# A change to a kernel

A Trainium2 kernel in raw Bass. Each change is traced through the code before it is run; then its result is given, and at the end why.

## The inputs

From the reference program:

~~~python
kernel_name = 'mk_vit_tower_d1_tok_img1024_r4_7aa954'
~~~

The reference program's inputs, by name, type and shape:

~~~text
x: float32 [64, 96, 96, 3]
L0_tok_W: float32 [768, 256]
L0_attn_latent_w: float32 [256, 72]
L0_attn_latent_b: float32 [72]
L0_attn_Wd_w: float32 [16, 256, 72]
L0_attn_Wd_b: float32 [16, 72]
L0_attn_out_w: float32 [1152, 256]
L0_attn_out_b: float32 [256]
L0_ffn_w_gate: float32 [1024, 256]
L0_ffn_w_up: float32 [1024, 256]
L0_ffn_w_down: float32 [256, 1024]
~~~

## The kernel

This version passes the check below. Parts that the changes do not touch are left out, as marked.

~~~python
from contextlib import ExitStack
import concourse.bass as bass
from concourse import mybir
ALU = mybir.AluOpType
ACT = mybir.ActivationFunctionType
AX = mybir.AxisListType
F32 = mybir.dt.float32
F32R = mybir.dt.float32r
F16 = mybir.dt.float16
BF16 = mybir.dt.bfloat16
I32 = mybir.dt.int32
P = 128
# ... lines 13 to 19 left out
C = 256
KC = C // P
H, L = 16, 72
I = 1024
# ... lines 24 to 29 left out
G = 8
# ... lines 31 to 34 left out
NJ = TOK // T8
REST = TOK - NJ * T8
PAIRS = G // 2
# ... lines 38 to 44 left out
def vit_tower(nc, x, consts, tok_w, lat_w, lat_b, wd_w, wd_b, out_w, out_b, w_gate, w_up, w_down, out):
    x_rows = x.rearrange("b (g p) w c -> (b g) (p w c)", p=PATCH)
    out_rows = out.rearrange("b (g w) c -> (b g) w c", w=GRID)
    with ExitStack() as whole:
        def sb(name, shape, dt, stack=whole):
            return stack.enter_context(nc.sbuf_tensor(name, shape, dt))
        def sem(name):
            return whole.enter_context(nc.semaphore(name))
        ps = whole.enter_context(nc.psum_tensor("ps", [P, 8, 512], F32))
# ... lines 54 to 57 left out
        h = sb("h", [P, TILES, C], F32)
# ... lines 59 to 65 left out
        ow_hi = sb("ow_hi", [P, LC, C], F16)
        ow_lo = sb("ow_lo", [P, LC, C], F16)
        wgT = sb("wgT", [P, KC, I], BF16)
        wuT = sb("wuT", [P, KC, I], BF16)
        wdT = sb("wdT", [P, NI, C], BF16)
# ... lines 71 to 79 left out
        ow = z[:, :, 0:C]
# ... lines 81 to 84 left out
        with ExitStack() as one:
# ... lines 86 to 89 left out
            tokw = sb("tokw", [P, FC, C], F32, one)
            tokw_hi = sb("tokw_hi", [P, FC, C], F32R, one)
            tokw_lo = sb("tokw_lo", [P, FC, C], F32R, one)
# ... lines 93 to 100 left out
            mv = sb("mv", [P, 2, 2], F32, one)
            std = sb("std", [P, 2], F32, one)
            rstd = sb("rstd", [P, 2], F32, one)
            xn = sb("xn", [P, 2, C], F32, one)
# ... lines 105 to 150 left out
            def since(t, n):
                return not isinstance(t, int) or t >= n
            def column(xnT, k, w):
                if isinstance(w, int) and w == 0:
                    k, w = k - 1, GRID
                view = xnT[:, :, k * P * GRID:(k + 1) * P * GRID].rearrange("p c (t w) -> p c t w", w=GRID)
                return view[:, :, :, bass.ds(w - 1, 1)].rearrange("p c t o -> p c (t o)")
# ... lines 158 to 167 left out
            def _(pool):
                for t in range(TILES):
# ... lines 170 to 173 left out
                    pool.tensor_scalar(xo[:, t % 2, :].rearrange("p (a r) -> p a r", r=RUN), xr[:, k % 2, :, w, :],
                                       1.0, None, ALU.mult).then_inc(x_ordered, 1)
            @block.scalar
            def _(act):
# ... lines 178 to 184 left out
                with nc.allow_non_contiguous_dma(reason="bias vectors"):
# ... lines 186 to 195 left out
                def step(k, w, u, has_last, has_tile, has_next):
# ... lines 197 to 199 left out
                    if has_tile:
                        act.wait_ge(embedded, t + 1)
                        nc.scalar.copy(h[:, bass.ds(BLOCKS * w + k, 1), :], ps[:, 4 + u:5 + u, 0:C]).then_inc(h_kept, 1)
                        act.wait_ge(mv_done, t + 1)
                        nc.scalar.activation(std[:, u:u + 1], mv[:, u, 1:2], ACT.Sqrt, bias=eps[:, 0:1]).then_inc(std_done, 1)
                    if has_last:
                        act.wait_ge(xn_transposed, t)
                        nc.scalar.copy(column(xnT_hi, k, w), ps[:, 7 - u, 0:C].rearrange("p (k t) -> p k t", k=KC)).then_inc(xn_hi, 1)
                act.wait_ge(memsets, 2)
                def weights(part):
# ... lines 210 to 213 left out
                    nc.scalar.activation(wq_hi[:, kc].rearrange("p c l h -> p (c l) h"), wd[:, kc].rearrange("p h m -> p m h"),
                                         ACT.Identity, scale=shrink[:, 0:1]).then_inc(w_hi_done, 1)
                    if kc == KC - 1:
                        nc.scalar.activation(lat_hi[:, :, :], lat[:, :, :], ACT.Identity, scale=shrink[:, 1:2]).then_inc(w_hi_done, 1)
                tower(act, lambda: x_high(0, 0), step, weights)
            @block.vector
            def _(dve):
# ... lines 221 to 228 left out
                dve.tensor_tensor(tokw_lo[:, :, :], tokw[:, :, :], tokw_hi[:, :, :].bitcast(F32), ALU.subtract).then_inc(tokw_split, 1)
                def x_low(t, u):
                    dve.wait_ge(x_hi, t + 1)
                    dve.tensor_tensor(xT_lo[:, u, :, :].rearrange("p (a c) t -> p a (c t)", a=2), ps[:, 2 * u:2 * u + 2, 0:3 * P],
                                      xT_hi[:, u, :, :].bitcast(F32).rearrange("p (a c) t -> p a (c t)", a=2), ALU.subtract).then_inc(x_split, 1)
                def step(k, w, u, has_last, has_tile, has_next):
# ... lines 235 to 237 left out
                    if has_tile:
                        tile = h[:, bass.ds(BLOCKS * w + k, 1), :].rearrange("p o c -> p (o c)")
# ... lines 240 to 244 left out
                        dve.bn_aggr(mv[:, u, :], stats[:, u, :]).then_inc(mv_done, 1)
                        dve.wait_ge(std_done, t + 1)
                        dve.reciprocal(rstd[:, u:u + 1], std[:, u:u + 1]).then_inc(rstd_done, 1)
# ... lines 248 to 250 left out
                        dve.tensor_scalar(xn[:, u, :], tile, mv[:, u, 0:1],
                                          rstd[:, u:u + 1], ALU.subtract, ALU.mult).then_inc(normed, 1)
                    if has_last:
                        dve.wait_ge(xn_hi, t)
                        dve.tensor_tensor(column(xnT_lo, k, w), ps[:, 7 - u, 0:C].rearrange("p (k t) -> p k t", k=KC),
                                          column(xnT_hi, k, w), ALU.subtract).then_inc(xn_split, 1)
                def ranges(part):
# ... lines 258 to 269 left out
                    dve.scalar_tensor_tensor(out=most[:, 0:2], in0=bias_most[:, :], scalar=1.0 / 16, in1=most[:, 0:2],
                                             op0=ALU.mult, op1=ALU.max).then_inc(prep, 1)
                    dve.wait_ge(most_turned, 1)
                    dve.tensor_reduce(most3[:, 0:1], ps[0:3, 7, C:C + P], AX.X, ALU.max).then_inc(prep, 1)
# ... lines 274 to 278 left out
                    dve.tensor_scalar(pow_diag[:, :], ident[0:3, 0:3], pow3[:, 0:1], None, ALU.mult).then_inc(prep, 1)
                    dve.wait_ge(pow_spread, 1)
                    dve.tensor_copy(grow[:, :], ps[:, 7, C + P:C + P + 3]).then_inc(prep, 1)
                    dve.wait_ge(prep, 13)
                    dve.reciprocal(shrink[:, :], grow[:, :]).then_inc(prep, 1)
                    dve.scalar_tensor_tensor(out=exp_scale[:, :], in0=grow[:, 0:1], scalar=0.25, in1=grow[:, 1:2],
                                             op0=ALU.mult, op1=ALU.mult).then_inc(prep, 1)
                    dve.tensor_tensor(out_scale[:, :], grow[:, 1:2], grow[:, 2:3], ALU.mult).then_inc(prep, 1)
                    dve.wait_ge(prep, 16)
                    dve.tensor_scalar(qbias[:, :], qbias[:, :], shrink[:, 0:1], None, ALU.mult).then_inc(prep, 1)
                    dve.tensor_scalar(kbias[:, :], kbias[:, :], shrink[0:L, 1:2], None, ALU.mult).then_inc(prep, 1)
                def weights(part):
# ... lines 291 to 295 left out
                    dve.scalar_tensor_tensor(out=wq_lo[:, kc].rearrange("p c l h -> p (c l) h"), in0=wd[:, kc].rearrange("p h m -> p m h"),
                                             scalar=shrink[:, 0:1], in1=wq_hi[:, kc].rearrange("p c l h -> p (c l) h"),
                                             op0=ALU.mult, op1=ALU.subtract).then_inc(w_split, 1)
                    if kc == KC - 1:
                        dve.wait_ge(w_hi_done, KC + 1)
                        dve.scalar_tensor_tensor(out=lat_lo[:, :, :], in0=lat[:, :, :], scalar=shrink[:, 1:2], in1=lat_hi[:, :, :],
                                                 op0=ALU.mult, op1=ALU.subtract).then_inc(w_split, 1)
# ... lines 303 to 305 left out
            def _(pe):
# ... lines 307 to 313 left out
                def step(k, w, u, has_last, has_tile, has_next):
# ... lines 315 to 317 left out
                    if has_tile:
# ... lines 319 to 321 left out
                        for c in range(FC):
                            for n, (a, wt) in enumerate(((xT_hi, tokw_hi), (xT_lo, tokw_hi), (xT_hi, tokw_lo))):
                                mm = pe.matmul(ps[:, 4 + u, 0:C], a[:, u, c, :], wt[:, c, :],
                                               start=(c == 0 and n == 0), stop=(c == FC - 1 and n == 2))
                        mm.then_inc(embedded, 1)
                    if has_last:
# ... lines 328 to 330 left out
                        for kc in range(KC):
                            mm = pe.transpose(ps[:, 7 - u, kc * P:(kc + 1) * P], xn[:, 1 - u, kc * P:(kc + 1) * P], ident[:, :])
# ... lines 333 to 336 left out
                def weights(part):
                    if part == 3:
                        pe.wait_ge(xn_split, GRID * 2)
                        pe.wait_ge(prep, 8)
                        pe.transpose(ps[0:3, 7, C:C + P], most[:, 0:3], ident[:, :]).then_inc(most_turned, 1)
                        pe.wait_ge(prep, 12)
                        pe.matmul(ps[:, 7, C + P:C + P + 3], ones[0:3, :], pow_diag[:, :], start=True, stop=True).then_inc(pow_spread, 1)
                        pe.wait_ge(prep, 13)
                tower(pe, lambda: None, step, weights)
        with ExitStack() as two:
# ... lines 347 to 429 left out
            def early(g, n):
                return isinstance(g, int) and g < n
# ... lines 432 to 473 left out
            def _(pe):
                def q_chunk(g, c, after_out):
# ... lines 476 to 485 left out
                    for kc in range(KC):
                        for high_w, xt in ((True, xnT_hi), (True, xnT_lo), (False, xnT_hi)):
# ... lines 488 to 491 left out
                            mm = pe.matmul(ps[0:m, Q_BANKS[c % 3], 0:GT], w, xt[:, kc, bass.ds(g * GT, GT)],
# ... lines 493 to 517 left out
                def turn(g, n):
# ... lines 519 to 528 left out
                    tiles = [NJ * G + q for q in range(PAIRS)] if n == 0 else \
                        [j * G + 2 * (n - 1) + b for b in range(2) for j in range(NJ)]
                    for q, t in enumerate(tiles):
# ... lines 532 to 608 left out
                for n in range(3):
                    pe.wait_ge(ternary_done, n + 1)
                    for b in range(2):
                        bank = ps[:, 2 + 2 * n + b, :].bitcast(BF16)
                        for q in range(8):
                            if n < 2:
                                src = ternary[n][:, q * C + b * P:q * C + (b + 1) * P]
# ... lines 616 to 621 left out
            def _(act):
                def q_high(g, c):
                    act.wait_ge(q_psum, QN * g + c + 1)
                    if c < LC:
                        if c == 0 and not early(g, 1):
                            act.wait_ge(q_moved, 16 * LC * g)
                        nc.scalar.activation(qp[:, c, 0, :], ps[:, Q_BANKS[c % 3], 0:GT], ACT.Identity, bias=qbias[:, c:c + 1]).then_inc(q_hi, 1)
                    else:
                        if not early(g, 1):
                            act.wait_ge(v_turned, g)
                        nc.scalar.activation(kst[:, :, 0:2, :],
                                             ps[0:L, Q_BANKS[c % 3], 0:GT].rearrange("p (i t) -> p i t", i=G).unsqueeze(2).to_broadcast([L, G, 2, TOK]),
                                             ACT.Identity, bias=kbias[:, 0:1]).then_inc(q_hi, 1)
# ... lines 635 to 648 left out
                def step(g, has_scores, has_values, has_out, has_q):
# ... lines 650 to 652 left out
                    def exp():
                        if has_scores:
                            act.wait_ge(less_top, g + 1)
                            nc.scalar.activation(e[:, :], e[:, :], ACT.Exp, scale=exp_scale[:, 0:1]).then_inc(exps, 1)
# ... lines 657 to 661 left out
                    for i in range(G):
# ... lines 663 to 665 left out
                        if early(g, 1) and i < 3:
                            part = slice(i * LC // 3, (i + 1) * LC // 3)
                            nc.scalar.activation(ow_hi[:, part, :], ow[:, part, :], ACT.Identity, scale=shrink[:, 2:3]).then_inc(ow_hi_done, 1)
# ... lines 669 to 679 left out
                    if has_scores:
# ... lines 681 to 684 left out
                        for n in range(NJ + 1):
                            _, m, w, tile = SEGS[n]
                            ins = nc.scalar.copy(ap[:, tile:tile + m, 0:3:2, 0:w],
                                                 seg(a, n).unsqueeze(2).to_broadcast([P, m, 2, w]))
                        ins.then_inc(share_hi, 1)
                    if has_out:
                        for m in (1, 0):
                            act.wait_ge(out_psum, 2 * (g - 2) + 2 - m)
                            nc.scalar.activation(outT[:, m, :].rearrange("p (w r) -> p w r", w=GRID)[:, :, bass.ds((g - 2) * (GT // GRID), GT // GRID)],
                                                 ps[:, m, 0:GT].rearrange("p (r w) -> p w r", w=GRID), ACT.Identity,
                                                 bias=obias[:, m:m + 1], scale=out_scale[:, 0:1]).then_inc(out_kept, 1)
# ... lines 696 to 698 left out
                def round_ffn():
# ... lines 700 to 704 left out
                    for n in range(3):
                        nc.scalar.activation(ffn[n], ffn[n], ACT.Identity, bias=magic[:, 0:1], scale=wscale[:, n:n + 1]).then_inc(w_rounded, 1)
# ... lines 707 to 712 left out
            def _(dve):
                def q_low(g, c):
                    dve.wait_ge(q_hi, QN * g + c + 1)
                    if c < LC:
                        dve.scalar_tensor_tensor(out=qp[:, c, 1, :], in0=ps[:, Q_BANKS[c % 3], 0:GT], scalar=qbias[:, c:c + 1],
                                                 in1=qp[:, c, 0, :], op0=ALU.add, op1=ALU.subtract).then_inc(q_lo, 1)
                    else:
                        dve.scalar_tensor_tensor(out=kst[:, :, 2, :], in0=ps[0:L, Q_BANKS[c % 3], 0:GT].rearrange("p (i t) -> p i t", i=G),
                                                 scalar=kbias[:, 0:1], in1=kst[:, :, 0, :],
                                                 op0=ALU.add, op1=ALU.subtract).then_inc(q_lo, 1)
                def tile_q(g):
# ... lines 724 to 726 left out
                    for part in range(2):
# ... lines 728 to 731 left out
                        ins = dve.tensor_copy(qt_rest[:, part, :, :].rearrange("l m (b h t) -> l (m b) h t", b=2, h=H),
                                              tokens[:, :, :, NJ * T8:TOK])
                    ins.then_inc(q_tiled, 1)
                def add_mask(g):
# ... lines 736 to 738 left out
                    for n in range(NJ):
                        _, m, w, _ = SEGS[n]
                        bank, col = ((3, 0), (3, 64), (2, 0), (2, 192))[n]
                        dve.tensor_tensor(seg(s, n), ps[:, bank, col:col + m * w].rearrange("p (m w) -> p m w", w=w),
                                          mask[:, 32 - w:32].unsqueeze(1).to_broadcast([P, m, w]), ALU.add)
                    for b in range(2):
                        half = slice(b * P // 2, (b + 1) * P // 2)
                        ins = dve.tensor_tensor(
                            seg(s, NJ)[half], ps[half, 3, 192:192 + 2 * TOK * PAIRS]
                            .rearrange("p (m b w) -> p m b w", b=2, w=TOK)[:, :, b, :],
                            mask[half, 32:68].unsqueeze(1).to_broadcast([P // 2, PAIRS, TOK]), ALU.add)
                    ins.then_inc(masked, 1)
                def take_top(g):
                    dve.wait_ge(masked, g + 1)
                    for n in range(NJ + 1):
                        _, m, w, tile = SEGS[n]
                        ins = dve.tensor_reduce(top[:, tile:tile + m], seg(s, n), AX.X, ALU.max)
                    ins.then_inc(top_done, 1)
                def totals(g):
                    dve.wait_ge(exps, g + 1)
                    for n in range(NJ + 1):
                        _, m, w, tile = SEGS[n]
                        ins = dve.tensor_reduce(total[:, tile:tile + m], seg(e, n), AX.X, ALU.add)
                    ins.then_inc(total_done, 1)
# ... lines 763 to 765 left out
                    dve.reciprocal(rtotal[:, :], total[:, :]).then_inc(rtotal_done, 1)
# ... lines 767 to 769 left out
                def z_part(g, i):
# ... lines 771 to 778 left out
                    elif i == 5:
                        dve.wait_ge(z_hi_done, 3 * (g - 1))
                        dve.tensor_tensor(z_lo[:, 0:ZD, :], z[:, 0:ZD, :], z_hi[:, 0:ZD, :], ALU.subtract).then_inc(z_lo_dve, 1)
                def step(g, has_scores, has_values, has_out, has_q):
                    def q(c):
                        if has_q:
                            q_low(g + 1, c)
                    if has_values:
                        aT_keep(g - 1, 1)
                    if has_scores:
                        add_mask(g)
                    q(0)
                    if has_scores:
                        take_top(g)
                    for i in range(G):
                        q(i + 1)
                        if early(g, 1) and i < 3:
                            part = slice(i * LC // 3, (i + 1) * LC // 3)
                            dve.wait_ge(ow_hi_done, i + 1)
                            dve.scalar_tensor_tensor(out=ow_lo[:, part, :], in0=ow[:, part, :], scalar=shrink[:, 2:3], in1=ow_hi[:, part, :],
                                                     op0=ALU.mult, op1=ALU.subtract).then_inc(ow_split, 1)
                        if has_out:
                            z_part(g, i)
                        if has_values and i == 1:
                            aT_keep(g - 1, 3)
                        if has_values and i == 3:
                            aT_keep(g - 1, 4)
                        if has_scores and i == 4:
                            totals(g)
                    q(LC)
                    if has_q:
                        tile_q(g + 1)
                    if has_scores:
                        dve.wait_ge(share_hi, g + 1)
                        for n in range(NJ + 1):
                            _, m, w, tile = SEGS[n]
                            ins = dve.tensor_tensor(ap[:, tile:tile + m, 1, 0:w], seg(a, n), ap[:, tile:tile + m, 0, 0:w], ALU.subtract)
                        ins.then_inc(share_lo, 1)
                def first():
                    dve.memset(ap[:, :, :, :], 0.0).then_inc(ap_zero, 1)
                    for c in range(QN):
                        q_low(0, c)
                    tile_q(0)
                pipeline(dve, step, first)
                dve.wait_ge(sums_spread, 1)
                dve.tensor_scalar(wmean[:, :], ps[:, 7, 0:3], 1.0 / (C * I), EPS, ALU.mult, ALU.max).then_inc(mean_steps, 1)
                dve.wait_ge(mean_steps, 1)
                dve.reciprocal(wscale[:, :], wmean[:, :]).then_inc(mean_steps, 1)
                dve.scalar_tensor_tensor(out=gu_scale[:, :], in0=wmean[:, 0:1], scalar=wmean[:, 0:1], in1=wmean[:, 1:2],
                                         op0=ALU.mult, op1=ALU.mult).then_inc(mean_steps, 1)
                dve.wait_ge(mean_steps, 3)
                dve.tensor_scalar(gu_scale[:, :], gu_scale[:, :], 127.0 ** -3, None, ALU.mult).then_inc(mean_steps, 1)
                for n in range(3):
                    dve.wait_ge(w_rounded, n + 1)
                    dve.tensor_scalar(ternary[n], ffn[n], MAGIC, 1.0, ALU.subtract, ALU.min).then_inc(w_clipped, 1)
                    dve.wait_ge(w_clipped, n + 1)
                    dve.tensor_scalar(ternary[n], ternary[n], -1.0, None, ALU.max).then_inc(ternary_done, 1)
                for n in range(3):
                    dve.wait_ge(ffn_turned, 2 * n + 2)
                    dst = (wgT[:, 1, :], wuT[:, 1, :], wdT[:, NI // 2:NI, :].rearrange("p n c -> p (n c)"))[n]
                    dve.tensor_copy(dst, ps[:, 3 + 2 * n, :].bitcast(BF16)).then_inc(ffn_kept_v, 1)
            @block.gpsimd
            def _(pool):
                def step(g, has_scores, has_values, has_out, has_q):
                    if has_scores:
                        pool.wait_ge(top_done, g + 1)
                        if not early(g, 1):
                            pool.wait_ge(shares, g)
                        for n in range(NJ + 1):
                            ins = pool.tensor_tensor(seg(e, n), seg(s, n), per_tile(top, n), ALU.subtract)
                        ins.then_inc(less_top, 1)
                    if has_out:
                        pool.wait_ge(z_hi_done, 3 * (g - 2) + 2)
                        pool.tensor_tensor(z_lo[:, ZD:LC, :], z[:, ZD:LC, :], z_hi[:, ZD:LC, :], ALU.subtract).then_inc(z_lo_pool, 1)
                    if has_scores:
                        pool.wait_ge(rtotal_done, g + 1)
                        if not early(g, 1):
                            pool.wait_ge(share_lo, g)
                        for n in range(NJ + 1):
                            ins = pool.tensor_tensor(seg(a, n), seg(e, n), per_tile(rtotal, n), ALU.mult)
                        ins.then_inc(shares, 1)
                pipeline(pool, step)
        with ExitStack() as three:
            outT_pair = sb("outT_pair", [P, KC, 2 * P], F32, three)
            stats = sb("stats3", [P, 2, 6], F32, three)
# ... lines 864 to 869 stand in the diff
            xsquare = sb("xsquare", [P, 2], F32, three)
            xinv = sb("xinv", [P, 2], F32, three)
            xscale = sb("xscale", [P, 2], F32, three)
            xround = sb("xround", [P, 2, C], F32, three)
            xq = sb("xq", [P, 2, C], BF16, three)
            xqT = sb("xqT", [P, 2, KC, P], BF16, three)
            relu = sb("relu", [P, I], F32, three)
            square = sb("square", [P, 2, I], F32, three)
            act_h = sb("act_h", [P, 2, I], F32, three)
            unit = sb("unit", [P, TILES], F32, three)
            hmax = sb("hmax", [P, 1], F32, three)
            habs = sb("habs", [P, 1], F32, three)
            hinv = sb("hinv", [P, 1], F32, three)
            hscale = sb("hscale", [P, 1], F32, three)
# ... lines 884 to 889 stand in the diff
            h_sum = sem("h_sum")
# ... lines 891 to 896 stand in the diff
            xq_turned = sem("xq_turned")
            xqT_done = sem("xqT_done")
            gate_psum = sem("gate_psum")
            relu_done = sem("relu_done")
            square_done = sem("square_done")
            up_psum = sem("up_psum")
            h_done = sem("h_done")
            scale_steps = sem("scale_steps")
            rounded = sem("rounded")
            hq_done = sem("hq_done")
# ... lines 907 to 916 stand in the diff
            def tower(eng, slot):
                for q in range(-2, 1):
                    for j in range(2):
                        slot(q, j, 2 * q + j)
                with eng.Fori(1, PAIRS3 - 2) as q:
                    for j in range(2):
                        slot(q, j, 2 * q + j)
                for q in range(PAIRS3 - 2, PAIRS3 + 1):
                    for j in range(2):
                        slot(q, j, 2 * q + j)
            def plain3(dve):
                dve.wait_ge(memsets, 3)
            @block.sync
            def _(sp):
                for w in range(GRID):
                    for k in range(BLOCKS):
                        sp.wait_ge(final, BLOCKS * w + k + 1)
                        sp.dma_start(out_rows[k * P:(k + 1) * P, w, :], h[:, BLOCKS * w + k, :]).then_inc(stored, 16)
                sp.wait_ge(stored, 16 * TILES)
            @block.tensor
            def _(pe):
                def slot(q, j, t):
                    if there(t + 1):
                        x = xqT[:, 1 - j, :, :]
                        pe.wait_ge(xqT_done, q + j + 1)
                        if there(t):
                            pe.wait_ge(relu_done, t + 1)
                        for half in range(2):
                            for kc in range(KC):
                                mm = pe.matmul(ps[:, 2 + half, :], x[:, kc, :], wgT[:, kc, half * 512:(half + 1) * 512],
                                               start=(kc == 0), stop=(kc == KC - 1))
                        mm.then_inc(gate_psum, 1)
# ... lines 949 to 955 stand in the diff
                    if there(t + 1):
                        if there(t):
                            pe.wait_ge(h_done, t + 1)
                        for half in range(2):
                            for kc in range(KC):
                                mm = pe.matmul(ps[:, 4 + half, :], x[:, kc, :], wuT[:, kc, half * 512:(half + 1) * 512],
                                               start=(kc == 0), stop=(kc == KC - 1))
                        mm.then_inc(up_psum, 1)
                    if j == 0 and there(q + 2, PAIRS3):
                        pe.wait_ge(pair_kept, q + 3)
                        if there(q + 1, PAIRS3):
                            pe.wait_ge(h_sum, q + 2)
                        for i in range(2):
                            for m in range(KC):
                                mm = pe.transpose(ps[:, 0, i * C + m * P:i * C + (m + 1) * P],
                                                  outT_pair[:, m, i * P:(i + 1) * P], ident[:, :])
                        mm.then_inc(o_turned, 1)
                    if j == 0 and there(q + 1, PAIRS3):
                        pe.wait_ge(xq_done, q + 2)
                        if there(q, PAIRS3):
                            pe.wait_ge(xqT_done, q + 1)
                        bank = ps[:, 1, :].bitcast(BF16)
                        for i in range(2):
                            for kc in range(KC):
                                mm = pe.transpose(bank[:, i * C + kc * P:i * C + (kc + 1) * P], xq[:, i, kc * P:(kc + 1) * P], identb[:, :])
                        mm.then_inc(xq_turned, 1)
                    if there(t - 1):
                        pe.wait_ge(hq_done, t)
                        if there(t - 2):
                            pe.wait_ge(hqT_done, t - 1)
                        bank = ps[:, 6, :].bitcast(BF16)
                        for n in range(NI):
                            mm = pe.transpose(bank[:, n * P:(n + 1) * P], hq[:, n * P:(n + 1) * P], identb[:, :])
                        mm.then_inc(hq_turned, 1)
                tower(pe, slot)
            @block.gpsimd
            def _(pool):
                def slot(q, j, t):
                    if j == 0 and there(q + 2, PAIRS3):
                        if there(q + 1, PAIRS3):
                            pool.wait_ge(o_turned, q + 2)
                        pool.tensor_copy(outT_pair[:, :, :], outT[:, :, bass.ds(2 * P * (q + 2), 2 * P)]).then_inc(pair_kept, 1)
                    if there(t + 1):
                        pool.wait_ge(relu_done, t + 2)
# ... lines 1000 to 1005 stand in the diff
                def slot(q, j, t):
                    if there(t + 1):
                        act.wait_ge(gate_psum, t + 2)
                        if there(t):
                            act.wait_ge(square_done, t + 1)
                        nc.scalar.activation(relu[:, :], ps[:, 2:4, :].rearrange("p a b -> p (a b)"), ACT.Relu).then_inc(relu_done, 1)
                    if j == 1 and there(q + 2, PAIRS3):
                        act.wait_ge(mv3_done, 2 * (q + 3))
                        nc.scalar.activation(std[:, :], mv[:, :, 1:2].rearrange("p i o -> p (i o)"), ACT.Sqrt, bias=eps[:, 0:1]).then_inc(std3_done, 1)
                    if there(t - 1):
                        act.wait_ge(scale_steps, SS * (t - 1) + 4)
                        if there(t - 2):
# ... lines 1018 to 1023 stand in the diff
                    if there(t - 1):
# ... lines 1025 to 1031 stand in the diff
                            ins = nc.scalar.activation(xround[:, i, :], xn[:, i, :], ACT.Identity, bias=magic[:, 0:1], scale=xscale[:, i:i + 1])
                        ins.then_inc(xrounded, 1)
                tower(act, slot)
            @block.vector
            def _(dve):
                def slot(q, j, t):
                    first_half = j == 0 and there(q + 2, PAIRS3)
                    second_half = j == 1 and there(q + 2, PAIRS3)
                    pair = h[:, bass.ds(2 * (q + 2), 2), :] if first_half or second_half else None
                    tiles = [h[:, bass.ds(2 * (q + 2) + i, 1), :].rearrange("p o c -> p (o c)") for i in range(2)] if pair is not None else None
                    n = IS * (q + 2)
                    s = SS * t
                    if there(t):
                        unit_t = unit[:, bass.ds(t, 1)]
                        dve.wait_ge(square_done, t + 1)
                        dve.wait_ge(up_psum, t + 1)
# ... lines 1048 to 1053 stand in the diff
                    if there(t - 1):
                        dve.wait_ge(rounded, t)
# ... lines 1056 to 1067 stand in the diff
                            dve.wait_ge(xq_turned, q + 1)
                        dve.tensor_scalar(xq[:, :, :], xround[:, :, :], MAGIC, 127.0, ALU.subtract, ALU.min).then_inc(xq_done, 1)
                    if there(t):
                        dve.wait_ge(scale_steps, s + 1)
                        dve.tensor_scalar(habs[:, :], hmax[:, :], unit_t, EPS, ALU.mult, ALU.max).then_inc(scale_steps, 1)
# ... lines 1073 to 1084 stand in the diff
                    if first_half:
                        plain3(dve)
                        dve.wait_ge(h_sum, q + 3)
                        for i in range(2):
# ... lines 1089 to 1100 stand in the diff
                        plain3(dve)
                        dve.wait_ge(stats3_done, q + 3)
# ... lines 1103 to 1116 stand in the diff
_INS = ['x', 'L0_tok_W', 'L0_attn_latent_w', 'L0_attn_latent_b', 'L0_attn_Wd_w', 'L0_attn_Wd_b', 'L0_attn_out_w',
        'L0_attn_out_b', 'L0_ffn_w_gate', 'L0_ffn_w_up', 'L0_ffn_w_down']
def _constants(np):
    p = np.arange(P)[:, None]
    full = np.where(np.arange(NJ * T8)[None] <= (NJ - 1) * T8 + p % T8, 0.0, -3e38)
    rest = np.where(np.arange(TOK)[None] <= NJ * T8 + p % REST, 0.0, -3e38)
    return np.concatenate([np.eye(P), full, rest], 1).astype(np.float32)
def kernel(**inputs):
    import numpy as _np
    import concourse.bacc as _bacc
    from concourse import mybir as _mybir
    from concourse.bass_utils import run_bass_kernel_spmd as _run
    nc = _bacc.Bacc("TRN2", target_bir_lowering=False, num_devices=1)
    arrays, args = {}, {}
    for name in _INS:
        a = _np.ascontiguousarray(inputs[name])
        arrays[f"in_{name}_dram"] = a
        args[name] = nc.dram_tensor(f"in_{name}_dram", a.shape, _mybir.dt.from_np(a.dtype), kind="ExternalInput").ap()
    consts = _constants(_np)
    arrays["in_consts_dram"] = consts
    consts_ap = nc.dram_tensor("in_consts_dram", consts.shape, F32, kind="ExternalInput").ap()
    out = nc.dram_tensor("out_0_dram", (IMAGES, TOK, C), F32, kind="ExternalOutput").ap()
    vit_tower(nc, args['x'], consts_ap, *[args[n] for n in _INS[1:]], out)
    r = _run(nc, [arrays], core_ids=[0])
    return r.results[0]["out_0_dram"]
~~~

## The check

Each version is built for the chip and then run in the instruction-level simulator with its race detector on. The run must end, and the outputs must be finite and agree with the reference within bounds. A version can fail by a data race, a semaphore race, a deadlock, NaN or inf, wrong values, a read of memory that it has not written, or a refusal by the build. The simulator fills memory that was never written with NaN and refuses most reads of bytes that still belong to an earlier tile.

## Change 1, to the kernel above

~~~diff
--- before.py
+++ after.py
@@ -864,6 +864,7 @@
             mv = sb("mv3", [P, 2, 2], F32, three)
             std = sb("std3", [P, 2], F32, three)
             rstd = sb("rstd3", [P, 2], F32, three)
+            shift = sb("shift", [P, 2], F32, three)
             xn = sb("xn3", [P, 2, C], F32, three)
             xmax = sb("xmax", [P, 2], F32, three)
             xabs = sb("xabs", [P, 2], F32, three)
@@ -884,6 +885,7 @@
             deq = sb("deq", [P, 2], F32, three)
             hround = sb("hround", [P, I], F32, three)
             hq = sb("hq", [P, I], BF16, three)
+            down = sb("down", [P, 2, C], F32, three)
             hqT = sb("hqT", [P, NI, P], BF16, three)
             pair_kept = sem("pair_kept")
             o_turned = sem("o_turned")
@@ -891,6 +893,8 @@
             stats3_done = sem("stats3_done")
             mv3_done = sem("mv3_done")
             std3_done = sem("std3_done")
+            shift_done = sem("shift_done")
+            xn_done = sem("xn_done")
             in_steps = sem("in_steps")
             xrounded = sem("xrounded")
             xq_done = sem("xq_done")
@@ -907,10 +911,11 @@
             hq_turned = sem("hq_turned")
             hqT_done = sem("hqT_done")
             down_psum = sem("down_psum")
+            down_kept = sem("down_kept")
             final = sem("final")
             stored = sem("stored")
             PAIRS3 = TILES // 2
-            IS, SS = 9, 5
+            IS, SS = 7, 5
             block = three.enter_context(nc.Block())
             def there(n, count=TILES):
                 return not isinstance(n, int) or 0 <= n < count
@@ -949,7 +954,7 @@
                     if there(t - 2):
                         pe.wait_ge(hqT_done, t - 1)
                         if there(t - 3):
-                            pe.wait_ge(final, t - 2)
+                            pe.wait_ge(down_kept, t - 2)
                         for n in range(NI):
                             mm = pe.matmul(ps[:, 7, 0:C], hqT[:, n, :], wdT[:, n, :], start=(n == 0), stop=(n == NI - 1))
                         mm.then_inc(down_psum, 1)
@@ -1000,6 +1005,11 @@
                         if there(t - 1):
                             pool.wait_ge(h_done, t)
                         pool.tensor_tensor(square[:, 1 - j, :], relu[:, :], relu[:, :], ALU.mult).then_inc(square_done, 1)
+                    if there(t - 2):
+                        tile = h[:, bass.ds(t - 2, 1), :].rearrange("p o c -> p (o c)")
+                        pool.wait_ge(memsets, 4)
+                        pool.wait_ge(down_kept, t - 1)
+                        pool.tensor_tensor(tile, tile, down[:, j, :], ALU.add).then_inc(final, 1)
                 tower(pool, slot)
             @block.scalar
             def _(act):
@@ -1018,6 +1028,18 @@
                             act.wait_ge(hq_done, t - 1)
                         nc.scalar.activation(hround[:, :], act_h[:, 1 - j, :], ACT.Identity,
                                              bias=magic[:, 0:1], scale=hscale[:, 0:1]).then_inc(rounded, 1)
+                    if j == 1 and there(q + 2, PAIRS3):
+                        act.wait_ge(memsets, 4)
+                        act.wait_ge(shift_done, q + 3)
+                        for i in range(2):
+                            ins = nc.scalar.activation(xn[:, i, :], h[:, bass.ds(2 * (q + 2) + i, 1), :].rearrange("p o c -> p (o c)"),
+                                                       ACT.Identity, bias=shift[:, i:i + 1], scale=rstd[:, i:i + 1])
+                        ins.then_inc(xn_done, 1)
+                    if there(t - 2):
+                        act.wait_ge(down_psum, t - 1)
+                        if isinstance(t, int) and t >= 4:
+                            act.wait_ge(final, t - 3)
+                        nc.scalar.activation(down[:, j, :], ps[:, 7, 0:C], ACT.Identity, scale=deq[:, j:j + 1]).then_inc(down_kept, 1)
                     if j == 0 and there(q + 1, PAIRS3):
                         act.wait_ge(xq_turned, q + 2)
                         nc.scalar.copy(xqT[:, :, :, :].rearrange("p i k t -> p (i k t)"), ps[:, 1, :].bitcast(BF16)[:, 0:2 * C]).then_inc(xqT_done, 1)
@@ -1025,7 +1047,7 @@
                         act.wait_ge(hq_turned, t)
                         nc.scalar.copy(hqT[:, :, :].rearrange("p n t -> p (n t)"), ps[:, 6, :].bitcast(BF16)).then_inc(hqT_done, 1)
                     if j == 1 and there(q + 2, PAIRS3):
-                        act.wait_ge(in_steps, IS * (q + 2) + 8)
+                        act.wait_ge(in_steps, IS * (q + 2) + 6)
                         if there(q + 1, PAIRS3):
                             act.wait_ge(xq_done, q + 2)
                         for i in range(2):
@@ -1048,6 +1070,12 @@
                         if there(t - 2):
                             dve.wait_ge(rounded, t - 1)
                         dve.tensor_tensor(act_h[:, j, :], square[:, j, :], ps[:, 4:6, :].rearrange("p a b -> p (a b)"), ALU.mult).then_inc(h_done, 1)
+                    if second_half:
+                        dve.wait_ge(std3_done, q + 3)
+                        dve.reciprocal(rstd[:, :], std[:, :]).then_inc(in_steps, 1)
+                        dve.wait_ge(in_steps, n + 1)
+                        dve.scalar_tensor_tensor(out=shift[:, :], in0=mv[:, :, 0:1].rearrange("p i o -> p (i o)"), scalar=-1.0,
+                                                 in1=rstd[:, :], op0=ALU.mult, op1=ALU.mult).then_inc(shift_done, 1)
                     if there(t):
                         dve.wait_ge(h_done, t + 1)
                         dve.tensor_reduce(hmax[:, :], act_h[:, j, :], AX.X, ALU.max, apply_absolute_value=True).then_inc(scale_steps, 1)
@@ -1056,12 +1084,6 @@
                         if there(t - 2):
                             dve.wait_ge(hq_turned, t - 1)
                         dve.tensor_scalar(hq[:, :], hround[:, :], MAGIC, 127.0, ALU.subtract, ALU.min).then_inc(hq_done, 1)
-                    if there(t - 2):
-                        tile = h[:, bass.ds(t - 2, 1), :].rearrange("p o c -> p (o c)")
-                        dve.wait_ge(down_psum, t - 1)
-                        dve.wait_ge(scale_steps, SS * (t - 1))
-                        dve.scalar_tensor_tensor(out=tile, in0=ps[:, 7, 0:C], scalar=deq[:, j:j + 1], in1=tile,
-                                                 op0=ALU.mult, op1=ALU.add).then_inc(final, 1)
                     if j == 0 and there(q + 1, PAIRS3):
                         dve.wait_ge(xrounded, q + 2)
                         if there(q, PAIRS3):
@@ -1073,12 +1095,6 @@
                     if first_half:
                         dve.wait_ge(o_turned, q + 3)
                         dve.tensor_tensor(pair, pair, ps[:, 0, :].rearrange("p (i c) -> p i c", i=2), ALU.add).then_inc(h_sum, 1)
-                    if second_half:
-                        dve.wait_ge(std3_done, q + 3)
-                        dve.reciprocal(rstd[:, :], std[:, :]).then_inc(in_steps, 1)
-                        dve.wait_ge(in_steps, n + 1)
-                        for i in range(2):
-                            dve.tensor_scalar(xn[:, i, :], tiles[i], mv[:, i, 0:1], rstd[:, i:i + 1], ALU.subtract, ALU.mult).then_inc(in_steps, 1)
                     if there(t):
                         dve.wait_ge(scale_steps, s + 2)
                         dve.reciprocal(hinv[:, :], habs[:, :]).then_inc(scale_steps, 1)
@@ -1089,12 +1105,14 @@
                             ins = dve.bn_stats(stats[:, i, :], tiles[i])
                         ins.then_inc(stats3_done, 1)
                     if second_half:
-                        dve.wait_ge(in_steps, n + 3)
+                        dve.wait_ge(xn_done, q + 3)
                         dve.tensor_reduce(xmax[:, :], xn[:, :, :], AX.X, ALU.max, apply_absolute_value=True).then_inc(in_steps, 1)
                     if there(t):
                         dve.wait_ge(scale_steps, s + 3)
                         dve.scalar_tensor_tensor(out=hscale[:, :], in0=hinv[:, :], scalar=127.0, in1=unit_t,
                                                  op0=ALU.mult, op1=ALU.mult).then_inc(scale_steps, 1)
+                        if there(t - 2):
+                            dve.wait_ge(down_kept, t - 1)
                         dve.scalar_tensor_tensor(out=deq[:, j:j + 1], in0=habs[:, :], scalar=1.0 / 127, in1=wmean[:, 2:3],
                                                  op0=ALU.mult, op1=ALU.mult).then_inc(scale_steps, 1)
                     if first_half:
@@ -1103,14 +1121,14 @@
                         for i in range(2):
                             dve.bn_aggr(mv[:, i, :], stats[:, i, :]).then_inc(mv3_done, 1)
                     if second_half:
-                        dve.wait_ge(in_steps, n + 4)
+                        dve.wait_ge(in_steps, n + 2)
                         dve.tensor_scalar(xabs[:, :], xmax[:, :], EPS, None, ALU.max).then_inc(in_steps, 1)
-                        dve.wait_ge(in_steps, n + 5)
+                        dve.wait_ge(in_steps, n + 3)
                         dve.reciprocal(xinv[:, :], xabs[:, :]).then_inc(in_steps, 1)
                         dve.tensor_tensor(xsquare[:, :], xabs[:, :], xabs[:, :], ALU.mult).then_inc(in_steps, 1)
-                        dve.wait_ge(in_steps, n + 6)
+                        dve.wait_ge(in_steps, n + 4)
                         dve.tensor_scalar(xscale[:, :], xinv[:, :], 127.0, None, ALU.mult).then_inc(in_steps, 1)
-                        dve.wait_ge(in_steps, n + 7)
+                        dve.wait_ge(in_steps, n + 5)
                         dve.scalar_tensor_tensor(out=unit[:, bass.ds(2 * (q + 2), 2)], in0=xsquare[:, :], scalar=gu_scale[:, 0:1], in1=xabs[:, :],
                                                  op0=ALU.mult, op1=ALU.mult).then_inc(in_steps, 1)
                 tower(dve, slot)
~~~

### Trace

1. Hunks in order.
- `shift` [P,2] and `down` [P,2,C] are new SBUF tensors; `shift_done`, `xn_done` and `down_kept` are new semaphores.
- `IS` goes from 9 to 7.
- PE: bank 7 reuse waits on `down_kept, t - 2` in place of `final`.
- Pool: a new add `tile += down[:, j, :]` increments `final`.
- ACT: new `xn` activations, a new copy of bank 7 into `down` scaled by `deq`, and the `xround` wait becomes `+ 6`.
- DVE: `rstd` moves earlier and `shift` is added. The `final` and `xn` blocks go. `xmax` waits `xn_done`, `deq` waits `down_kept`, and the `in_steps` waits drop by 2.

2. `in_steps` count. Per pair DVE increments: rstd 1, xmax 2, xabs 3, xinv 4, xsquare 5, xscale 6, unit 7. That is seven, equal to `IS`. The waits are n+1 before `shift`, n+2 before `xabs`, n+3 before `xinv`, n+4 before `xscale` and n+5 before `unit`. Each names the producer of its operand. For q=-2, n=0 and ACT's `xround` waits 6, which is xscale; for q=-1, n=7 and it waits 13. The renumbering is consistent.

3. Who writes `shift` and `rstd` before ACT reads them? DVE waits `std3_done, q + 3`, writes `rstd`, waits n+1, then writes `shift` with `shift_done`. ACT waits `shift_done, q + 3` (1 at q=-2), so both are complete. Overwriting them a pair later is ordered, because DVE has waited `xn_done, q + 3` before `xmax`. Algebra: `rstd*h + (-mean*rstd)` equals `(h-mean)*rstd`; only fp32 rounding changes.

4. `xn` is now written on ACT. RAW: `xmax` waits `xn_done`, and `xround` on ACT waits `in_steps` n+6, which lies behind that DVE wait. WAR: may the next pair overwrite `xn` while `xround` reads it? DVE waits `xrounded, q + 2` for `xq` at the next j=0 slot, before the next `shift`, and ACT's overwrite waits on that `shift_done`. The read of `h` follows `h_sum`, stats, aggr, std and shift in one chain. This is closed.

5. `deq` into ACT's copy. The removed DVE block carried `scale_steps, SS * (t - 1)`, and the new copy carries no such wait. Is deq of tile t-2 complete at slot t? For t up to TILES, `hround` above it on ACT waits `SS * (t - 1) + 4`, which exceeds 5(t-1). At t=TILES+1, `there(t - 1)` is false, so that wait is absent. There the copy waits `down_psum`, TILES. PE's matmul waited `hqT_done`, TILES, which needs `hq_turned`, which needs `hq_done`, TILES, from a DVE instruction issued after the last `deq`. The Trainium skill's PSUM page states that the VectorE queue is strict FIFO, and semaphore updates attached to an engine instruction fire on its completion. The later DVE result therefore comes after `deq`.

6. `deq` overwrite. Slot t writes `deq[:, j]` for tile t while the copy of tile t-2 reads the same column. The added `dve.wait_ge(down_kept, t - 1)` stands just before it; slot 2 waits 1, slot 3 waits 2, slot TILES-1 waits TILES-2. Closed.

7. `down` overwrite, the suspicious one: ACT waits `final, t - 3` only `if isinstance(t, int) and t >= 4`. In the `Fori` t is a register, so no such wait is emitted there. At slot 4, `down[:, 0]` is rewritten after the slot-2 copy; has Pool's slot-2 add read it? Pool's next slot (3) issues square of tile 4 after that add, giving `square_done` 5. ACT's relu in slot 4 waits `square_done, t + 1` = 5 before reaching its copy. GpSimd FIFO is per Q7 core: a core begins the square after finishing its share of the add, and the GPSIMD page says an instruction completes only when all eight cores are done. Completion of the square thus covers the add's reads. In the tail relu disappears from t=TILES-1, and there the integer wait `final, t - 3` names tile t-4 exactly, the previous user of the half. The head stops at t=1, where no copy exists. Every trip is covered.

8. Bank 7. PE at slot t waits `down_kept, t - 2`, the evacuation of tile t-3, before the next `start=True`. At slot 2 there is no prior tile; at slot 3 the wait is 1. ACT reads after `down_psum, t - 1`. DVE no longer touches the bank in this loop, so no engine pair meets there unordered.

9. Pool's add and `h`. It waits `down_kept, t - 1`, which is behind ACT's earlier `xn` read and the DVE chain that summed and read tile t-2. DVE works on pair q+2, which is disjoint from tile t-2. `sp` waits `final` in tile order, and one engine increments it, in order. Both operands are fp32 in SBUF, so Pool needs no PSUM.

10. Cycles. In a j=1 slot, DVE `act_h` needs `up_psum` from PE slot t-1, then `shift` needs ACT's std, early in the same slot. ACT: relu, std, hround (needs hscale of slot t-1), xn (needs shift), down (needs PE's slot-t matmul, behind gate only). DVE then takes xmax after `xn_done`, and deq after `down_kept`. ACT's xround comes after its down and needs xscale, so DVE is released before it. In a j=0 slot `h_sum` needs PE's o transposes, after up, which needs `h_done` from DVE's first line. Pool's add is last in its slot and needs ACT's down of that slot; relu of slot t needs only Pool's square of slot t-1, placed before that slot's add. No loop forms.

11. `memsets, 4` on ACT and Pool: does the count reach 4? The increments are in omitted lines; printed waits use 2 and 3. A total of 3 would hang. The printed lines cannot settle it, so some risk stays.

12. Space and operands. Growth is about 2 KiB per partition in a phase whose larger printed tensors are modest (square 8192 B, act_h 8192 B); the total cannot be formed. Per-partition `bias` and `scale` on Identity are legal ScalarE operands, and the strided `mv[:, :, 0:1]` view mirrors the variance view in form.

13. Weighing: the riskiest access is ACT's unguarded rewrite of `down[:, j, :]` in the loop, closed by `act.wait_ge(square_done, t + 1)` behind Pool's in-order adds. The residual doubt is the unseen `memsets` total. The expectation is that the version passes.

Verdict before the run: it passes the check (chance of passing: 77 in 100).

### Result

The version passed the check.

## Why change 1 passed

A near version failed with a data race:

~~~text
RaceCondition: Single-core race (core 0)
WRITE(down) without proper synchronization with prior op READ(down) which is Pool instruction #151, but this WRITE is only synchronized with Pool instructions through #150.
Prior Instruction I-4598 :  PL TensorTensor wait:S[down_kept]>=14 out=[dt.float32@h_set+3328:[[4608, 128], [1, 256]]] in=[dt.float32@h_set+3328:[[4608, 128], [1, 256]], dt.float32@down_set+256:[[512, 128], [1, 256]]] op=AluOpType.add  update:S[final]++1
[cut]
~~~

From that version to this one (the hunks that bear on the fault; 8 others are left out):

~~~diff
--- before.py
+++ after.py
@@ -1026,6 +1029,15 @@
                         nc.scalar.activation(hround[:, :], act_h[:, 1 - j, :], ACT.Identity,
                                              bias=magic[:, 0:1], scale=hscale[:, 0:1]).then_inc(rounded, 1)
+                    if j == 1 and there(q + 2, PAIRS3):
+                        act.wait_ge(memsets, 4)
+                        act.wait_ge(shift_done, q + 3)
+                        for i in range(2):
+                            ins = nc.scalar.activation(xn[:, i, :], h[:, bass.ds(2 * (q + 2) + i, 1), :].rearrange("p o c -> p (o c)"),
+                                                       ACT.Identity, bias=shift[:, i:i + 1], scale=rstd[:, i:i + 1])
+                        ins.then_inc(xn_done, 1)
                     if there(t - 2):
                         act.wait_ge(down_psum, t - 1)
+                        if isinstance(t, int) and t >= 4:
+                            act.wait_ge(final, t - 3)
                         nc.scalar.activation(down[:, j, :], ps[:, 7, 0:C], ACT.Identity, scale=deq[:, j:j + 1]).then_inc(down_kept, 1)
                     if j == 0 and there(q + 1, PAIRS3):
~~~

The weakest place is ACT's rewrite of `down[:, j, :]` while Pool's add of two slots earlier may still read that half.

While relu is issued, slot t waits `square_done, t + 1`. That square is in Pool's slot t-1, behind the slot t-2 add, so the register loop needs no further wait.

The message's stride of 4608 is 18*256, so TILES is 18. Relu is absent from slot 17 on. Nothing else ACT waits for in slot 17 covers the slot-15 add: `scale_steps` 84 comes from slot 16, and `down_psum` 16 follows slot 16's `hqT`.

The near version's message fits. The named read waits `down_kept` 14 and touches h+3328, which is 13*256, and down+256: the slot-15 add of tile 13. The write is likely ACT's slot-17 copy. Relu in slot 16 waited on Pool only for `square_done` 17, issued before that add; #150 is likely that square.

Here `act.wait_ge(final, t - 3)` waits 14 at slot 17, the adds of tiles 0 to 13; 15 and 16 follow at slots 18 and 19. The rule, from the code and the message: a rewrite needs a wait reaching the last read on the other engine.

On a chip. No chip run of this version is shown, and a pass in the simulator leaves that open.

The trace in hindsight. The forecast was right. Step 7 decided it: it found that relu "disappears from t=TILES-1" and that `final, t - 3` names tile t-4. At slot 17 that is tile 13, the message's tile.

Step 10 is false in "needs only Pool's square of slot t-1": relu also waits `gate_psum, t + 2`. The step also leaves out the tail wait on `final`; it points back to Pool's slot t-2 add, so it forms no cycle.

Step 11 rested on left-out lines. The pass settles that `memsets` reaches 4. Step 12 could not total the space; the build settles that it fits. Its growth is 2048 + 8 = 2056 bytes.

To carry over. When a buffer's reader moves to another engine in a software pipeline, check each reuse in the drain trips, where the instruction whose wait ordered it in the loop is no longer issued.
